# A change to a kernel

A Trainium2 kernel in raw Bass. Each change is traced through the code before it is run; then its result is given, and at the end why.

## The inputs

From the reference program:

~~~python
kernel_name = 'mk_gnn_ffn_d4_gnn_r8_af9ec4'
~~~

The reference program's inputs, by name, type and shape:

~~~text
x: float32 [384, 512]
src: int32 [6144]
dst: int32 [6144]
L0_gnn_Wv: float32 [512, 512]
L0_gnn_bv: float32 [512]
L0_gnn_Ww: float32 [1024, 1024]
L0_gnn_bw: float32 [1024]
L0_gnn_Wa: float32 [128, 1]
L0_gnn_ba: float32 [1]
L0_gnn_gamma: float32 [512]
L0_gnn_beta: float32 [512]
L1_gnn_W0: float32 [512, 512]
L1_gnn_b0: float32 [512]
L1_gnn_W1: float32 [512, 512]
L1_gnn_b1: float32 [512]
L1_gnn_W2: float32 [512, 512]
L1_gnn_b2: float32 [512]
L1_gnn_gn_weight: float32 [512]
L1_gnn_gn_bias: float32 [512]
L1_gnn_gn_mean_scale: float32 [512]
L1_ffn_w_up: float32 [256, 512]
L1_ffn_w_down: float32 [512, 256]
L2_gnn_W: float32 [512, 512]
L2_gnn_b: float32 [512]
L2_ffn_w_gating: float32 [512, 6]
L2_ffn_gamma: float32 [512]
L2_ffn_w1: float32 [6, 512, 256]
L2_ffn_w2: float32 [6, 256, 512]
L3_gnn_W_self: float32 [512, 512]
L3_gnn_W_neigh: float32 [512, 512]
L3_gnn_bias: float32 [512]
L3_gnn_gamma: float32 [512]
L3_gnn_beta: float32 [512]
L3_ffn_gate_w: float32 [64, 512]
L3_ffn_gate_b: float32 [64]
L3_ffn_w1: float32 [64, 512, 256]
L3_ffn_w3: float32 [64, 512, 256]
L3_ffn_w2: float32 [64, 256, 512]
~~~

## The kernel

This version passes the check below. Parts that the changes do not touch are left out, as marked.

~~~python
from contextlib import ExitStack
import concourse.bass as bass
from concourse import mybir
N = 384
D = 512
E = 6144
P = 128
NT = N // P
KD = D // P
ET = E // P
H = 8
HD = D // H
HW = 2 * HD
F1 = 256
E2, F2 = 6, 256
E3, F3 = 64, 256
G3, TOPG, K3 = 8, 4, 8
ROUTED_SCALE = 2.5
LN_EPS = 1e-5
EPS = 1e-5
NEG = -3.0e38
NEG_FLOOR = -1.0e37
# ... lines 23 to 29 stand in the diff
NPAIR = (E3 + NOV) // 2
NOH = 4
NSM = 3
NPR = 6
NXG = 4
f32 = mybir.dt.float32
bf16 = mybir.dt.bfloat16
f16 = mybir.dt.float16
i32 = mybir.dt.int32
u32 = mybir.dt.uint32
SRC_PART = (slice(0, P * (NT - 1)), slice(P * (NT - 1), N))
NORMS = ("1", "3", "5", "6", "6b", "7", "8")
def nth(norm, tiles):
    return NT * NORMS.index(norm) + tiles
# ... lines 44 to 46 left out
def build(nc, a, out):
    ctx = ExitStack()
    with ctx:
# ... lines 50 to 52 left out
        def S(name):
            if name not in sems:
                sems[name] = ctx.enter_context(nc.semaphore(name))
            return sems[name]
        tab_src = nc.dram_tensor("tab_src", (N, ROW), f32, kind="Internal").ap()
        tab_dst = nc.dram_tensor("tab_dst", (N, ROW), f32, kind="Internal").ap()
        score = nc.dram_tensor("score", (N * N, H), f32, kind="Internal").ap()
        tok_tab = nc.dram_tensor("tok_tab", (N, D), f32, kind="Internal").ap()
        slot_tab = nc.dram_tensor("slot_tab", (N * E3, 4), i32, kind="Internal").ap()
        pick_out = nc.dram_tensor("pick_out", (N * K3, D), f32, kind="Internal").ap()
        R1 = sb("R1", 18432)
        R2 = sb("R2", 18688)
        WK = R1[:, 15360:18432]
        x_s = sb("x_s", NT * D)
        xn_s = sb("xn_s", NT * D)
# ... lines 68 to 70 left out
        rows = sb("rows", 4 * D)
# ... lines 72 to 77 left out
        before_s = sb("before_s", 2 * P)
        ones, tri = before_s[:, 0:P], before_s[:, P:2 * P]
# ... lines 80 to 86 left out
        e_i = sb("e_i", 3 * ET, i32)
        e_f = sb("e_f", 4 * ET)
        e_h = sb("e_h", 2 * ET, f16)
        w_e = sb("w_e", ET * H)
        slot0 = sb("slot0", E3 * 4, i32)
# ... lines 92 to 96 left out
        x3 = x_s[:, :].rearrange("p (t d) -> p t d", t=NT)
        xn3 = xn_s[:, :].rearrange("p (t d) -> p t d", t=NT)
        xT = xT_s[:, :].rearrange("p (k n) -> p k n", k=KD)
        cnt = cnt_s[:, :].rearrange("p (t n) -> p t n", t=NT)
        cntI = cntI_s[:, :].rearrange("p (t n) -> p t n", t=NT)
        src_i, dst_i, row_i = (e_i[:, j * ET:(j + 1) * ET] for j in range(3))
        src_f, dst_f, key_f, dup_f = (e_f[:, j * ET:(j + 1) * ET] for j in range(4))
        src_h, dst_h = e_h[:, 0:ET], e_h[:, ET:2 * ET]
        w_e3 = w_e[:, :].rearrange("p (t h) -> p t h", h=H)
        rec4 = rec[:, :].rearrange("p (t k c) -> p t k c", t=NT, k=K3)
        def r1(o, n, **kw):
# ... lines 108 to 119 stand in the diff
        probsT = [v.rearrange("p (c n) -> p c n", c=NT) for v in
                  [xT_s[:, 0:NT * N]] + [r1(10368 + NT * N * j, NT * N) for j in range(H - 1)]]
        wbuf = [r1(3072 * j, 3072) for j in range(5)] + [R2[:, 7680 + 3072 * j:10752 + 3072 * j] for j in range(3)]
        w13 = [w[:, 0:2048].rearrange("p (k n) -> p k n", k=KD) for w in wbuf]
        w2e = [w[:, 2048:3072].rearrange("p (c n) -> p c n", c=2) for w in wbuf]
        L1W = R2[:, 0:6144].rearrange("p (l k n) -> p l k n", l=3, k=KD)
        F2W2 = R2[:, 0:6144].rearrange("p (e c n) -> p e c n", e=E2, c=2)
        F2W1 = R2[:, 6144:12288].rearrange("p (e k n) -> p e k n", e=E2, k=KD)
        L2W = R2[:, 12288:14336].rearrange("p (k n) -> p k n", k=KD)
        L3S = R2[:, 14336:16384].rearrange("p (k n) -> p k n", k=KD)
        L3N = R2[:, 16384:18432].rearrange("p (k n) -> p k n", k=KD)
        gateW = R2[:, 18432:18688].rearrange("p (k n) -> p k n", k=KD)
        B0 = 6144
        V = R2[:, B0:B0 + 1536].rearrange("p (t d) -> p t d", t=NT)
        wu = R2[:, B0 + 1536:B0 + 2560]
        wd = R2[:, B0 + 2560:B0 + 3584]
        bvr = R2[:, B0 + 3584:B0 + 4096]
        g0r = R2[:, B0 + 4096:B0 + 4608]
        b0r = R2[:, B0 + 4608:B0 + 5120]
        bwr = R2[:, B0 + 5120:B0 + 6144]
        oh = R2[:, 0:768].bitcast(bf16).rearrange("p (b s n) -> p b s n", b=2, s=2)
        attT = R1[:, 0:1536].rearrange("p (k n) -> p k n", k=KD)
        war = R2[:, 768:896]
        bar = R2[:, 896:897]
        y0 = R2[:, 1024:2560].rearrange("p (t d) -> p t d", t=NT)
        ye = R2[:, 2560:4096].rearrange("p (t d) -> p t d", t=NT)
        yr = R2[:, 4096:5632].rearrange("p (t d) -> p t d", t=NT)
        xws = WK[:, 0:1536].rearrange("p (t d) -> p t d", t=NT)
        gT = WK[:, 1536:3072].rearrange("p (k n) -> p k n", k=KD)
        y6 = R2[:, 12288:13824].rearrange("p (t d) -> p t d", t=NT)
        ye7 = R2[:, 4096:5632].rearrange("p (t d) -> p t d", t=NT)
        hid = [WK[:, 768 * j:768 * j + 768].rearrange("p (c n) -> p c n", c=2) for j in range(2)]
        xg = [R2[:, D * j:D * j + D] for j in range(NXG)]
        xeT = [R2[:, 2048 + D * j:2048 + D * j + D].rearrange("p (k n) -> p k n", k=KD) for j in range(2)]
        act = [R2[:, 3072 + F3 * j:3072 + F3 * j + F3] for j in range(2)]
        hmid = [R2[:, 3584 + F3 * j:3584 + F3 * j + F3] for j in range(2)]
        hT = [R2[:, 4096 + F3 * j:4096 + F3 * j + F3].rearrange("p (c n) -> p c n", c=2) for j in range(2)]
        ysb = [R2[:, 4608 + D * j:4608 + D * j + D] for j in range(2)]
        spread = [R2[:, 5632 + N * j:5632 + N * j + N] for j in range(NSM)]
        slot_oh = [R2[:, 16896 + N * j:16896 + N * j + N].rearrange("p (t n) -> p t n", t=NT) for j in range(NOH)]
        b2r, b3r, g3r, be3r = (rows[:, D * j:D * j + D] for j in range(4))
# ... lines 161 to 194 left out
        pb = [ctx.enter_context(nc.psum_tensor(f"bank{j}", [P, 512], f32)) for j in range(8)]
# ... lines 196 to 199 left out
        def V_(name, n):
            if name not in small:
                small[name] = sm[:, used[0]:used[0] + n]
                used[0] += n
                assert used[0] <= 1536
            return small[name]
# ... lines 206 to 208 left out
        def rest(eng, one_expert, before=None, after=None):
# ... lines 210 to 221 left out
        def _(sp):
            sp.dma_start(x3, xin.rearrange(tiles, p=P)).then_inc(S("x_loaded"), 16)
            sp.dma_start(src_i, srcd.rearrange("(p t) -> p t", p=P)).then_inc(S("edges_loaded"), 16)
            sp.dma_start(dst_i, dstd.rearrange("(p t) -> p t", p=P)).then_inc(S("edges_loaded"), 16)
            ww = a["L0_Ww"].rearrange("(c p) n -> p c n", p=P)
            sp.dma_start(Ww[:, 0:4, :], ww[:, 0:4, :]).then_inc(S("Ww_loaded_src"), 16)
            sp.dma_start(Ww[:, 4:8, :], ww[:, 4:8, :]).then_inc(S("Ww_loaded_dst"), 16)
            for row, name in ((bwr, "L0_bw"), (bvr, "L0_bv"), (g0r, "L0_gamma"), (b0r, "L0_beta"),
                              (war, "L0_Wa"), (bar, "L0_ba")):
                sp.dma_start(row, a[name].partition_broadcast(P)).then_inc(S("rows0_loaded"), 16)
            sp.dma_start(Wv, a["L0_Wv"].rearrange(chunks, p=P)).then_inc(S("Wv_loaded"), 16)
            sp.dma_start(wu.rearrange("p (k n) -> p k n", k=KD), a["L1_wu"].rearrange(chunks, p=P)).then_inc(S("bit_w_loaded"), 16)
# ... lines 234 to 254 stand in the diff
                sp.dma_start(rows[:, D * j:D * j + D], a[name].partition_broadcast(P)).then_inc(S("rows_loaded"), 16)
            sp.dma_start(gateb[:, :], a["L3_gate_b"].partition_broadcast(P)).then_inc(S("rows_loaded"), 16)
            sp.dma_start(wg, a["L2_w_gating"].rearrange(chunks, p=P)).then_inc(S("weights_loaded"), 16)
            sp.dma_start(cols[:, :], a["fcols"]).then_inc(S("rows_loaded"), 16)
            sp.dma_start(L2W, a["L2_W"].rearrange(chunks, p=P)).then_inc(S("weights_loaded"), 16)
            sp.dma_start(L3S, a["L3_self"].rearrange(chunks, p=P)).then_inc(S("weights_loaded"), 16)
            sp.dma_start(L3N, a["L3_neigh"].rearrange(chunks, p=P)).then_inc(S("weights_loaded"), 16)
            sp.dma_start(gateW, a["L3_gate_w"].rearrange(chunks, p=P)).then_inc(S("weights_loaded"), 16)
            sp.wait_ge(S("x_ready"), NT * 0 + NT)
            for l in range(3):
                sp.dma_start(L1W[:, l], a[f"L1_W{l}"].rearrange(chunks, p=P)).then_inc(S(f"L1W{l}_loaded"), 16)
# ... lines 266 to 277 left out
            for t in range(NT):
                sp.wait_ge(S("xn_ready"), nth("8", t + 1))
# ... lines 280 to 284 left out
            for e in range(E3, E3 + NOV):
                over_e = sp.value_load(over_id[0:1, e - E3:e - E3 + 1], min_val=0, max_val=E3 - 1)
                sp.wait_ge(S("y_psum"), (e - NWB) // 2 + 1)
                sp.dma_start(wbuf[e % NWB], a["L3_w"][bass.ds(over_e, 1)].rearrange("e p n -> p (e n)")).then_inc(S(f"expert_w{e % NWB}"), 16)
            def load_rest(sp, s, e, nth_):
                sp.wait_ge(S("rest_turn"), nth_)
                sp.dma_start(rest_rec[:, :], slot_tab.rearrange("(s p e) c -> s p e c", s=NT, p=P)[s, :, bass.ds(e, 1), :]).then_inc(S("rest_loaded"), 16)
                sp.dma_start(wbuf[0], a["L3_w"][bass.ds(e, 1)].rearrange("e p n -> p (e n)")).then_inc(S("rest_loaded"), 16)
            rest(sp, load_rest, lambda: sp.wait_ge(S("slots_written"), 16 * NT * K3), lambda: sp.wait_ge(S("rest_turn"), E3 * NT + 1))
            for t in range(NT):
                sp.wait_ge(S("x_ready"), NT * 7 + t + 1)
                sp.dma_start(out[P * t:P * t + P, :], x3[:, t]).then_inc(S("out_stored"), 16)
            sp.wait_ge(S("out_stored"), 16 * NT)
        @block.gpsimd
        def _(pool):
            done = [0]
            def step(ins):
                done[0] += 1
# ... lines 303 to 309 stand in the diff
            step(pool.memset(ones[:, :], 1.0))
            step(pool.affine_select(out=tri[:, :], in_=ones[:, :], compare_op=ALU.is_gt, fill=0.0, base=0,
                                    pattern=[[-1, P]], channel_multiplier=1))
            step(pool.affine_select(out=trib[:, :], in_=ones[:, :], compare_op=ALU.is_gt, fill=0.0, base=0,
                                    pattern=[[1, P]], channel_multiplier=-1))
            step(pool.tensor_copy(identb[:, :], ident[:, :]))
            step(pool.tensor_copy(onesb[:, :], ones[:, :]))
            step(pool.iota(iota_h[:, :], pattern=[[1, N]], base=0, channel_multiplier=0, **imprecise))
            step(pool.iota(iota64[:, :], pattern=[[1, E3]], base=0, channel_multiplier=0, **imprecise))
            step(pool.iota(fall48[:, :], pattern=[[0, 3], [-1, 16]], base=16, channel_multiplier=0, **imprecise))
            step(pool.memset(tri8[:, :], 1.0))
            t8 = tri8[:, :].rearrange("p (g m) -> p g m", g=G3)
            step(pool.affine_select(out=t8, in_=t8, compare_op=ALU.is_gt, fill=0.0, base=0,
                                    pattern=[[1, G3], [-1, G3]], channel_multiplier=0))
            s4 = slot0[:, :].rearrange("p (e c) -> p e c", c=4)
            for c, value in enumerate((N, N * K3, 0, 0)):
                pool.memset(s4[:, :, c], value).then_inc(S("no_token_ready"), 1)
            step(pool.memset(rec[:, :], 0))
            step(pool.iota(iota_m[:, :], pattern=[[1, N]], base=-N, channel_multiplier=0, **imprecise))
            step(pool.iota(tok_w4[:, :, :, 0], pattern=[[P, NT], [0, E3]], base=-N, channel_multiplier=1, **imprecise))
            step(pool.iota(over_tw4[:, :, :, 0], pattern=[[P, NT], [0, NOV]], base=-N, channel_multiplier=1, **imprecise))
            step(pool.memset(V_("zero", 1), 0.0))
# ... lines 332 to 359 stand in the diff
                gather_dst(t)
            for t in range(ET):
# ... lines 362 to 369 stand in the diff
            for j, w in enumerate((wu, wd)):
                q = wq[:, 1024 * j:1024 * j + 1024]
                step(pool.tensor_scalar(q, w, half_sc[:, j:j + 1], None, ALU.is_gt))
                step(pool.tensor_scalar(w, w, half_sc[:, 2 + j:3 + j], None, ALU.is_lt))
                pool.tensor_tensor(out=q, in0=q, in1=w, op=ALU.subtract).then_inc(S("wq_ready"), 1)
            pool.wait_ge(S("shifter_in_ready"), 1)
            for t in range(NT):
                pool.tensor_tensor(out=x3[:, t, :], in0=x3[:, t, :], in1=xn3[:, t, :], op=ALU.add).then_inc(S("shifter_added"), 1)
            pool.wait_ge(S("x_ready"), NT * 6)
            for j in range(NXG):
                pool.memset(xg[j], 0.0).then_inc(S("xg_cleared"), 1)
            pool.wait_ge(S("tokens_stored"), 16 * NT)
            pool.wait_ge(S("xg_cleared"), NXG)
            def gather_tokens(i):
# ... lines 384 to 387 left out
                pool.indirect_dma_start(out=xg[j], out_offset=None, in_=tok_tab[:, :],
                                        in_offset=bass.IndirectOffsetOnAxis(ap=slot_tok[:, i:i + 1], axis=0),
                                        bounds_check=N - 1, oob_is_err=False).then_inc(S(f"tokens_gathered{j}"), 16)
# ... lines 391 to 394 left out
            def scatter_records():
                pool.wait_ge(S("slots_filled"), 16 * NT)
                for t in range(NT):
                    pool.wait_ge(S("picks_ready"), t + 1)
                    for k in range(K3):
                        c = t * K3 + k
                        pool.indirect_dma_start(out=slot_tab[:, :], out_offset=bass.IndirectOffsetOnAxis(ap=pick_row[:, c:c + 1], axis=0),
                                                in_=rec4[:, t, k, :], in_offset=None, bounds_check=N * E3 - 1,
                                                oob_is_err=False).then_inc(S("slots_written"), 16)
# ... lines 404 to 406 left out
            def move_rest(pool, s, e, nth_):
                pool.wait_ge(S("rest_loaded"), nth_ * 32)
                hold(0)
                pool.indirect_dma_start(out=xg[0], out_offset=None, in_=tok_tab[:, :],
                                        in_offset=bass.IndirectOffsetOnAxis(ap=rest_rec[:, 0:1], axis=0),
                                        bounds_check=N - 1, oob_is_err=False).then_inc(S("rest_gathered"), 16)
# ... lines 413 to 416 left out
        def _(pe):
            def transposes(norm, t, src=xn3):
                pe.wait_ge(S("xn_ready"), nth(norm, t + 1))
                for k in range(KD):
                    last = pe.transpose(pb[t][:, P * k:P * k + P], src[:, t, P * k:P * k + P], ident[:, :])
                return last
            def project(t, bank, lhsT, rhs, cols_=slice(0, 512), chunks_=range(KD)):
                for k in chunks_:
                    last = pe.matmul(pb[bank][:, cols_], lhsT[:, k, P * t:P * t + P], rhs[:, k, :],
                                     start=(k == chunks_[0]), stop=(k == chunks_[-1]))
                return last
            pe.wait_ge(S("consts_ready"), 1)
# ... lines 429 to 446 stand in the diff
            pe.wait_ge(S("dst_half_ready"), 2 * NT)
            for e in range(ET):
                if e % 4 == 0:
                    g = e // 4
                    if g >= 2:
                        pe.wait_ge(S("dup_used"), g)
                    for j in range(4):
                        o = pb[6 + g % 2][:, P * j:P * j + P]
                        pe.matmul(o, src_h[:, e + j:e + j + 1].to_broadcast([P, P]), ident16[:, 0:P], start=True, stop=False)
                        last = pe.matmul(o, dst_h[:, e + j:e + j + 1].to_broadcast([P, P]), ident16[:, P:2 * P], start=False, stop=True)
                    last.then_inc(S("key_psum"), 1)
                if e % 4 == 2 and e // 4 < NT:
                    project(e // 4, 3 + e // 4, xT, Wv).then_inc(S("V_psum"), 1)
                pe.wait_ge(S("onehot_ready"), e + 1)
                for s in range(NT):
                    last = pe.matmul(pb[s][:, 0:N], oh[:, e % 2, 0, P * s:P * s + P], oh[:, e % 2, 1, :],
                                     start=(e == 0), stop=(e == ET - 1))
# ... lines 464 to 466 left out
            for t in range(NT):
                for s in range(NT):
                    pe.matmul(pb[6][:, t:t + 1], cnt[:, s, P * t:P * t + P], ones[:, 0:1], start=(s == 0), stop=(s == NT - 1))
            for s in range(NT):
                pe.matmul(pb[7][:, 0:N], ones[:, :], cnt[:, s, :], start=(s == 0), stop=(s == NT - 1))
            pe.wait_ge(S("bit_abs_ready"), 2)
            pe.matmul(pb[6][:, 8:10], ones[:, :], V_("wabs", 2), start=True, stop=True).then_inc(S("deg_psum"), 1)
# ... lines 474 to 514 left out
            for l in range(3):
                pe.wait_ge(S(f"L1W{l}_loaded"), 16)
                if l == 0:
                    for t in range(NT):
                        pe.wait_ge(S("xT_ready"), nth("3", t + 1))
                        project(t, 3 + t, xT, L1W[:, l]).then_inc(S("hw_psum"), 1)
                else:
                    for k in range(KD):
                        pe.wait_ge(S("hT_ready"), KD * (l - 1) + k + 1)
                        for t in range(NT):
                            last = pe.matmul(pb[3 + t][:, :], xT[:, k, P * t:P * t + P], L1W[:, l, k, :], start=(k == 0), stop=(k == KD - 1))
# ... lines 526 to 533 left out
            for k in range(KD):
                pe.wait_ge(S("hT_ready"), 2 * KD + k + 1)
                for t in range(NT):
                    last = pe.transpose(pb[3 + t][:, P * k:P * k + P], xT[:, k, P * t:P * t + P], ident[:, :])
# ... lines 538 to 566 left out
            for t in range(NT):
                pe.wait_ge(S("xT_ready"), nth("5", t + 1))
                project(t, 3 + t, xT, L2W).then_inc(S("hw5_psum"), 1)
# ... lines 570 to 580 left out
            for t in range(NT):
                pe.wait_ge(S("xT_ready"), nth("6", t + 1))
                for k in range(KD):
                    last = pe.matmul(pb[6][:, 8 * t:8 * t + E2], xT[:, k, P * t:P * t + P], wg[:, k, :], start=(k == 0), stop=(k == KD - 1))
# ... lines 585 to 588 left out
            pe.wait_ge(S("xT_ready"), nth("6b", NT))
            def hidden6(e):
                for c in range(2):
# ... lines 592 to 594 left out
                    for k in range(KD):
                        last = pe.matmul(pb[j % 3][:, 0:N], F2W1[:, e, k, P * c:P * c + P], xT[:, k, :], start=(k == 0), stop=(k == KD - 1))
# ... lines 597 to 619 left out
            pe.wait_ge(S("xT_ready"), nth("7", NT))
            for t in range(NT):
                for k in range(KD):
                    pe.matmul(pb[t][:, :], xT[:, k, P * t:P * t + P], L3S[:, k, :], start=(k == 0), stop=False)
# ... lines 624 to 632 left out
            for t in range(NT):
                pe.wait_ge(S("xT_ready"), nth("8", t + 1))
                for k in range(KD):
                    last = pe.matmul(pb[3][:, E3 * t:E3 * t + E3], xT[:, k, P * t:P * t + P], gateW[:, k, :], start=(k == 0), stop=(k == KD - 1))
# ... lines 637 to 740 left out
        def _(act_):
            def copy_T(norm, t):
                act_.wait_ge(S("xT_psum"), nth(norm, t + 1))
                act_.activation(xT[:, :, P * t:P * t + P], pb[t][:, :].rearrange("p (k n) -> p k n", k=KD), ACT.Copy).then_inc(S("xT_ready"), 1)
# ... lines 745 to 750 left out
                    if n_ < len(values) - 1:
                        last.then_inc(S("early_roots"), 1)
                if len(values) > 1:
                    act_.wait_ge(S("early_roots"), len(values) - 1)
                last.then_inc(S("root_ready"), 1)
            def row_roots():
                for t in range(NT):
                    roots((V_("rstd", 3)[:, t:t + 1], V_("mv", 6)[:, 2 * t + 1:2 * t + 2], LN_EPS))
            row_roots()
            for t in range(NT):
                copy_T("1", t)
# ... lines 762 to 770 stand in the diff
                    own = prod[t % 2][:, P * h:P * h + P]
                    act_.activation(own, own, ACT.Copy, accum_out=w_e3[:, t, h:h + 1]).then_inc(S("heads_summed"), 1)
            def copy_attended(part, h):
                unit = H * part + h
                act_.wait_ge(S("attended_psum"), unit + 1)
                own = slice(HD * (h % 2), HD * (h % 2) + HD)
                act_.activation(attT[own, h // 2, SRC_PART[part]], pb[3 + unit % 3][own, SRC_PART[part]], ACT.Copy).then_inc(S("attended_ready"), 1)
            for u in range(NT * H):
                i, h = divmod(u, H)
                if i == NT - 1:
                    act_.wait_ge(S("probsT_psum"), H + h + 1)
                    act_.activation(probsT[h][:, :, P:2 * P], pb[(H + h) % 3][:, 0:N].rearrange("p (c n) -> p c n", c=NT), ACT.Copy).then_inc(S("middle_probsT_ready"), 1)
# ... lines 783 to 787 left out
                act_.activation(probs[u % NPR], mt[i][:, :, h], ACT.Exp, bias=V_("nmax", 24)[:, u:u + 1],
                                accum_out=V_("psum_", 24)[:, u:u + 1]).then_inc(S("probs_ready"), 1)
# ... lines 790 to 802 left out
            for l in range(3):
                act_.wait_ge(S("hw_psum"), NT * l + 2)
                act_.activation(xws[:, 1, :], pb[4][:, :], ACT.Copy, scale=V_("dinv", 3)[:, 1:2]).then_inc(S("hw_ready"), 1)
                for k in range(KD):
                    act_.wait_ge(S("scaled_ready"), KD * l + k + 1)
                    act_.activation(gT[:, k, :], gT[:, k, :], ACT.Relu, bias=bcol[l][:, k:k + 1],
                                    accum_out=V_("gsum", 4)[:, k:k + 1]).then_inc(S("relu_ready"), 1)
                    act_.wait_ge(S("shift_ready"), KD * l + k + 1)
                    act_.activation(sq_scr[:, :], gT[:, k, :], ACT.Square, bias=V_("nshift", 4)[:, k:k + 1],
                                    accum_out=V_("gsq", 4)[:, k:k + 1]).then_inc(S("square_ready"), 1)
# ... lines 813 to 816 left out
            for t in range(NT):
                act_.wait_ge(S("xqT_psum"), t + 1)
                act_.activation(xqT[:, :, P * t:P * t + P], pbh[t][:, 0:512].rearrange("p (k n) -> p k n", k=KD), ACT.Copy).then_inc(S("xqT_ready"), 1)
            for t in range(NT):
                act_.wait_ge(S("hqT_psum"), t + 1)
                act_.activation(hqT[:, :, P * t:P * t + P], pbh[t][:, 0:256].rearrange("p (k n) -> p k n", k=2), ACT.Copy).then_inc(S("hqT_ready"), 1)
# ... lines 823 to 829 left out
            for t in (0, 2):
                act_.wait_ge(S("xT_psum"), nth("6b", t + 1))
                act_.wait_ge(S("gate6_psum"), 1)
                for k in range(KD):
                    last = act_.activation(xT[:, k, P * t:P * t + P], pb[t][:, P * k:P * k + P], ACT.Copy, scale=bcol[6][:, k:k + 1])
                last.then_inc(S("xT_ready"), 1)
            act_.wait_ge(S("raw6_ready"), 1)
            for t in range(NT):
                act_.activation(V_("ex6", 24)[:, 8 * t:8 * t + E2], V_("raw6", 24)[:, 8 * t:8 * t + E2], ACT.Exp,
                                bias=V_("nm6", 3)[:, t:t + 1], accum_out=V_("es6", 3)[:, t:t + 1]).then_inc(S("ex6_ready"), 1)
# ... lines 840 to 855 left out
            def copy_hT(i):
# ... lines 857 to 859 left out
                act_.activation(hT[i % 2], pb[6][:, 0:F3].rearrange("p (c n) -> p c n", c=2), ACT.Copy).then_inc(S("hT8_ready"), 1)
# ... lines 861 to 865 left out
            def evacuate(i):
# ... lines 867 to 869 left out
                act_.activation(ysb[i % 2], pb[7][:, :], ACT.Copy).then_inc(S("ye_ready"), 1)
# ... lines 871 to 877 left out
            def evacuate_rest(act_, s, e, nth_):
                act_.wait_ge(S("rest_psum"), nth_ * 4 - 3)
                act_.activation(xeT[0], pb[3][:, :].rearrange("p (k n) -> p k n", k=KD), ACT.Copy).then_inc(S("rest_evacuated"), 1)
# ... lines 881 to 883 left out
                act_.activation(hT[0], pb[6][:, 0:F3].rearrange("p (c n) -> p c n", c=2), ACT.Copy).then_inc(S("rest_evacuated"), 1)
                act_.wait_ge(S("rest_psum"), nth_ * 4)
                act_.activation(ysb[0], pb[7][:, :], ACT.Copy).then_inc(S("rest_evacuated"), 1)
            rest(act_, evacuate_rest)
        @block.vector
        def _(dve):
            issued = [0]
            def go(ins):
                issued[0] += 1
                return ins.then_inc(S("dve_step"), 1)
            def settle():
                dve.wait_ge(S("dve_step"), issued[0])
            def one(ins):
                go(ins)
                settle()
            def bc(ap, shape):
                return ap.to_broadcast(shape)
            ts, tt, stt = dve.tensor_scalar, dve.tensor_tensor, dve.scalar_tensor_tensor
# ... lines 902 to 905 left out
            def roots(ins):
                asked[0] += 1
                ins.then_inc(S("root_asked"), 1)
                settle()
# ... lines 910 to 917 left out
            def scaled_norm(y, scr, gamma, produce):
                for t in range(NT):
                    produce(t)
                    settle()
# ... lines 922 to 924 left out
                    go(stt(scr[:, t, :], y[:, t, :], mv[:, t, 0:1], gamma, ALU.subtract, ALU.mult))
                dve.wait_ge(S("root_ready"), asked[0])
                go(dve.reciprocal(rstd, rstd))
            def add_norm(scr):
                def add(t):
                    settle_but(0)
                    stt(x3[:, t, :], scr[:, t, :], rstd[:, t:t + 1], x3[:, t, :], ALU.mult, ALU.add).then_inc(S("x_ready"), 1)
                return add
            def layernorm(src, dst, norm=None, produce=None, produced=None):
# ... lines 934 to 956 left out
                if norm is None:
                    settle()
                else:
                    dve.wait_ge(S("xn_ready"), nth(norm, NT))
# ... lines 961 to 963 left out
            go(dve.tensor_copy(src_f, src_i))
            go(dve.tensor_copy(dst_f, dst_i))
            go(dve.tensor_copy(src_h, src_i))
            go(dve.tensor_copy(dst_h, dst_i))
            settle()
            one(stt(key_f, src_f, float(N), dst_f, ALU.mult, ALU.add))
# ... lines 970 to 973 left out
            settle()
# ... lines 975 to 979 left out
            settle()
            heads = "p (h c) -> p h c"
            waL3 = bc(waL[:, None, :], [P, H // 2, P])
            def linear_part(row, half, ready, bias=None):
                own, o = lsc[:, D * half:D * half + D].rearrange(heads, h=H // 2), 2 * D + H // 2 * half
                share = row[:, o:o + H // 2]
                one(tt(own, row[:, D * half:D * half + D].rearrange(heads, h=H // 2), waL3, ALU.mult))
                if bias is None:
                    ins = dve.tensor_reduce(share, own, AX, ALU.add)
                else:
                    one(dve.tensor_reduce(share, own, AX, ALU.add))
                    ins = ts(share, share, bias, None, ALU.add)
                ins.then_inc(ready, 1)
# ... lines 993 to 1013 stand in the diff
                go(ts(oh[:, t % 2, 0, :], iota_h[:, :], src_f[:, t:t + 1], None, ALU.is_equal))
                ts(oh[:, t % 2, 1, :], iota_h[:, :], dst_f[:, t:t + 1], None, ALU.is_equal).then_inc(S("onehot_ready"), 1)
                settle()
                if t % 4 == 0:
                    g = t // 4
# ... lines 1019 to 1033 stand in the diff
                if t % 4 == 3 and t // 4 < NT:
                    v = t // 4
                    dve.wait_ge(S("V_psum"), v + 1)
                    tt(V[:, v, :], pb[3 + v][:, :], bvr, ALU.add).then_inc(S("V_ready"), 1)
                if t == 16:
# ... lines 1039 to 1047 stand in the diff
                stt(prod[t % 2].rearrange(heads, h=H), ga[j][:, 0:2 * D].rearrange(heads, h=H), 0.0, bc(waR[:, None, :], [P, H, P]),
                    ALU.max, ALU.mult).then_inc(S("prod_ready"), 1)
                if t:
                    add_linear(t - 1)
            add_linear(ET - 1)
            dve.wait_ge(S("onehot_used"), ET)
            for s in range(NT):
                go(dve.tensor_copy(cnt[:, s, :], pb[s][:, 0:N]))
            settle()
            go(dve.tensor_copy(cntI_s[:, :], cnt_s[:, :]))
            outdeg = V_("outdeg", 3)
            go(dve.tensor_reduce(outdeg, cnt, AX, ALU.add))
            settle()
            for s in range(NT):
                go(tt(cntI[:, s, P * s:P * s + P], cntI[:, s, P * s:P * s + P], ident[:, :], ALU.add))
            settle()
# ... lines 1064 to 1091 left out
            go(ts(wsc, pb[6][:, 8:10], 1.0 / (D * F1), EPS, ALU.mult, ALU.max))
            settle()
# ... lines 1094 to 1103 left out
            settle()
# ... lines 1105 to 1108 left out
            for t in range(NT):
# ... lines 1110 to 1112 left out
                go(stt(yr[:, t, :], y0[:, t, :], 0.0, xn3[:, t, :], ALU.max, ALU.add))
# ... lines 1114 to 1120 left out
            for t in range(NT):
                go(stt(first[:, t, :], xn3[:, t, 64:112], 0.5, fall48[:, :], ALU.is_gt, ALU.mult))
            settle()
# ... lines 1124 to 1126 left out
            one(stt(idx, far, 0.0, idx, ALU.is_gt, ALU.mult))
# ... lines 1128 to 1143 left out
            settle()
# ... lines 1145 to 1147 left out
            settle()
# ... lines 1149 to 1152 left out
            settle()
# ... lines 1154 to 1156 left out
            settle()
            go(tt(res, leftf, rightf, ALU.add))
            go(ts(amp, amp, 2.0, None, ALU.mult))
            settle()
# ... lines 1161 to 1163 left out
            settle()
# ... lines 1165 to 1167 left out
            settle()
            for t in range(NT):
                for o, nib in ((0, rlo), (16, rhi)):
                    go(ts(first[:, t, o:o + 16], iota64[:, 0:16], nib[:, t:t + 1], amp[:, t:t + 1], ALU.is_equal, ALU.mult))
            settle()
# ... lines 1173 to 1181 left out
            def shift(l, k):
                dve.wait_ge(S("relu_ready"), KD * l + k + 1)
                stt(nshift[:, k:k + 1], gsum[:, k:k + 1], -1.0 / N, bcol[5][:, k:k + 1], ALU.mult, ALU.mult).then_inc(S("shift_ready"), 1)
            def graph_norm(l, k):
# ... lines 1186 to 1189 left out
                one(stt(add, nshift[:, k:k + 1], m, bcol[4][:, k:k + 1], ALU.mult, ALU.add))
                ts(xT[:, k, :], gT[:, k, :], m, add, ALU.mult, ALU.add).then_inc(S("hT_ready"), 1)
# ... lines 1192 to 1208 left out
            def quantise(v3, m, scale, q3, top_ready, f):
# ... lines 1210 to 1215 left out
                settle()
                for t in range(NT):
                    go(ts(v3[:, t, :], v3[:, t, :], ROUND, 127.0, ALU.subtract, ALU.min))
                settle()
                for t in range(NT):
                    ts(q3[:, t, :], v3[:, t, :], -128.0, None, ALU.max).then_inc(top_ready, 1)
            quantise(xn3, amax, xsc, xq, S("xq_ready"), D)
# ... lines 1223 to 1227 left out
            settle()
# ... lines 1229 to 1237 left out
            def add_bit_linear(t):
                dve.wait_ge(S("down_bit_psum"), t + 1)
                stt(x3[:, t, :], pb[3 + t][:, :], isc[:, t:t + 1], x3[:, t, :], ALU.mult, ALU.add).then_inc(S("x_ready"), 1)
# ... lines 1241 to 1251 left out
            for k in range(KD):
                if k == 0:
                    dve.wait_ge(S("gate6_psum"), 1)
                    dve.wait_ge(S("xT_psum"), nth("6b", 2))
                ins = ts(xT[:, k, P:2 * P], pb[1][:, P * k:P * k + P], bcol[6][:, k:k + 1], None, ALU.mult)
            ins.then_inc(S("xT_ready"), 1)
# ... lines 1258 to 1266 left out
            for t in range(NT):
# ... lines 1268 to 1276 left out
                settle()
                one(ts(gm6[:, 8 * t:8 * t + 8], iota64[:, 0:8], idx[:, t:t + 1], den6[:, t:t + 1], ALU.is_equal, ALU.mult))
            def add_expert6(e, t):
# ... lines 1280 to 1283 left out
                stt(x3[:, t, :], pb[(3, 4, 5, 7)[j % 4]][:, :], gm6[:, 8 * t + e:8 * t + e + 1], x3[:, t, :],
# ... lines 1285 to 1306 left out
            settle()
# ... lines 1308 to 1313 left out
            one(tt(ti, other, own, ALU.is_equal))
# ... lines 1315 to 1322 left out
            for t in range(NT):
# ... lines 1324 to 1326 left out
                go(dve.match_replace(replaced[:, t, :], v8, masked[:, t, :], NEG))
            settle()
            go(dve.tensor_copy(idx8f, smi[:, 0:24]))
            go(ts(WK[:, 1088:1280], WK[:, 896:1088], -2e38, None, ALU.is_lt))
            settle()
# ... lines 1332 to 1338 left out
            settle()
# ... lines 1340 to 1342 left out
            go(stt(place1[:, :, :], ps3, 1.0, picked[:, :, :], ALU.add, ALU.mult))
            settle()
            dve.tensor_copy(load_s[:, :], pb[7][:, E3 * NT:E3 * NT + E3]).then_inc(S("place_used"), 1)
            dve.wait_ge(S("place_used"), 1)
            def onehots(i):
                if i >= NOH:
                    dve.wait_ge(S("slots_psum"), i - NOH + 1)
                for h in range(2):
                    e = 2 * i + h
                    for t in range(NT):
                        if e < E3:
                            ts(slot_oh[i % NOH][:, t, CAP * h:CAP * h + CAP], iota_h[:, 1:CAP + 1], place1[:, t, e:e + 1], None, ALU.is_equal).then_inc(S("slot_onehot"), 1)
                        else:
                            ts(slot_oh[i % NOH][:, t, CAP * h:CAP * h + CAP], iota_h[:, CAP + 1:2 * CAP + 1], over_place3[:, t, e - E3:e - E3 + 1], None, ALU.is_equal).then_inc(S("slot_onehot"), 1)
# ... lines 1357 to 1371 left out
            def spread_slots(i):
# ... lines 1373 to 1375 left out
                ts(spread[i % NSM], iota_m[:, :], slot_f[:, 2 * i:2 * i + 1], slot_f[:, 2 * i + 1:2 * i + 2], ALU.is_equal, ALU.mult).then_inc(S("spread_ready"), 1)
# ... lines 1377 to 1389 left out
            def choose_overfull():
                one(tt(mine, bc(rank_b[:, None, :], [P, NOV, E3]), bc(iota64[:, 0:NOV, None], [P, NOV, E3]), ALU.is_equal))
# ... lines 1392 to 1398 left out
                settle()
# ... lines 1400 to 1432 left out
            def find_picks():
# ... lines 1434 to 1440 left out
                for t in range(NT):
                    go(stt(place[:, t, :], place1[:, t, :], float(E3), iota64[:, :], ALU.mult, ALU.add))
                settle()
                one(ts(place[:, :, :], place[:, :, :], -float(E3), None, ALU.add))
                one(tt(place[:, :, :], place[:, :, :], mine[:, 0:NT, :], ALU.add))
                for t in range(NT):
                    for k in range(K3):
                        c = K3 * t + k
                        go(stt(scr8[:, k, :], iota64[:, :], idx8f[:, c:c + 1], place[:, t, :], ALU.is_equal, ALU.mult, accum_out=pick_row_f[:, c:c + 1]))
                        go(stt(mine[:, k, :], iota64[:, :], idx8f[:, c:c + 1], tok_w4[:, t, :, 1], ALU.is_equal, ALU.mult, accum_out=recf[:, t, k, 2:3]))
                    settle()
                    dve.tensor_copy(pick_row[:, K3 * t:K3 * t + K3], pick_row_f[:, K3 * t:K3 * t + K3]).then_inc(S("picks_ready"), 1)
            rest_tok = V_("rest_tok", 1)
            def gate_rest(dve, s, e, nth_):
# ... lines 1455 to 1457 left out
                ts(spread[0], iota_h[:, 0:N], rest_tok, rest_rec[:, 2:3].bitcast(f32), ALU.is_equal, ALU.mult).then_inc(S("rest_spread"), 1)
# ... lines 1459 to 1464 left out
def kernel(x, src, dst, **w):
# ... lines 1466 to 1471 left out
    arrays = {
# ... lines 1473 to 1482 left out
        "L3_w": np.concatenate([
            np.concatenate([g["L3_ffn_w1"], g["L3_ffn_w3"]], axis=2).reshape(E3, KD, P, 2 * F3).transpose(0, 2, 1, 3).reshape(E3, P, KD * 2 * F3),
            g["L3_ffn_w2"].reshape(E3, 2, P, D).transpose(0, 2, 1, 3).reshape(E3, P, 2 * D)], axis=2),
        "fcols": np.concatenate([col(g[k]) for k in (
            "L1_gnn_b0", "L1_gnn_b1", "L1_gnn_b2", "L1_gnn_gn_weight", "L1_gnn_gn_bias", "L1_gnn_gn_mean_scale",
            "L2_ffn_gamma")], axis=1),
# ... lines 1489 to 1492 left out
    out = nc.dram_tensor("out", (N, D), f32, kind="ExternalOutput").ap()
# ... lines 1494 to 1496 left out
~~~

## The check

Each version is built for the chip and then run in the instruction-level simulator with its race detector on. The run must end, and the outputs must be finite and agree with the reference within bounds. A version can fail by a data race, a semaphore race, a deadlock, NaN or inf, wrong values, a read of memory that it has not written, or a refusal by the build. The simulator fills memory that was never written with NaN and refuses most reads of bytes that still belong to an earlier tile.

## Change 1, to the kernel above

~~~diff
--- before.py
+++ after.py
@@ -23,7 +23,8 @@
 ROUND = 1.5 * 2.0 ** 23
 SLOPE = 0.01
 ROW = 2 * D + H
-NGA = 6
+NGF = 13
+NGD = 6
 NWB = 8
 CAP = 64
 NOV = 8
@@ -108,12 +109,12 @@
             return R1[:, o:o + n]
         Ww = r1(0, 8192).rearrange("p (c n) -> p c n", c=8)
         Wv = r1(8192, 2048).rearrange("p (k n) -> p k n", k=KD)
-        ab = [r1(16320 + ROW * j, ROW) for j in range(2)]
-        ga = [r1(10240 + ROW * j, ROW) for j in range(NGA - 2)] + ab
-        gd = [r1(ROW * j, ROW) for j in range(NGA)]
-        lsc = r1(14400, 1024)
-        dup_s = R2[:, 1024:2048]
-        prod = [lsc, r1(ROW * NGA, 1024)]
+        dup_s = R2[:, 1024:1536]
+        prod = [R2[:, 1536:2560], r1(ROW * NGD, 1024)]
+        lsc = prod[0]
+        ab = [R2[:, 2560 + ROW * j:2560 + ROW * j + ROW] for j in range(NT)]
+        ga = [r1(10240 + ROW * j, ROW) for j in range(7)] + [R2[:, 12288 + ROW * j:12288 + ROW * j + ROW] for j in range(6)]
+        gd = [r1(ROW * j, ROW) for j in range(NGD)]
         mt = [r1(3072 * j, 3072).rearrange("p (n h) -> p n h", h=H) for j in range(NT)]
         probs = [r1(9216 + N * j, N) for j in range(3)] + [R2[:, 5632 + N * j:5632 + N * j + N] for j in (0,)] + [
             R2[:, 11264 + N * j:11264 + N * j + N] for j in range(2)]
@@ -234,21 +235,16 @@
             sp.dma_start(wd.rearrange("p (k n) -> p k n", k=2), a["L1_wd"].rearrange(chunks, p=P)).then_inc(S("bit_w_loaded"), 16)
             for t in range(NT):
                 sp.wait_ge(S("src_rows_ready"), 2 * t + 2)
-                sp.dma_start(tab_src[P * t:P * t + P, :], ab[0]).then_inc(S("src_rows_stored"), 16)
+                sp.dma_start(tab_src[P * t:P * t + P, :], ab[t]).then_inc(S("src_rows_stored"), 16)
+            for t in range(NT):
                 sp.wait_ge(S("dst_rows_ready"), 2 * t + 2)
-                sp.dma_start(tab_dst[P * t:P * t + P, :], ab[1]).then_inc(S("dst_rows_stored"), 16)
-                if t == 0:
-                    sp.wait_ge(S("no_token_ready"), 5)
-                    fill = score.rearrange("n h -> (n h)").rearrange("(q p c) -> q p c", p=P, c=1024)
-                    for q in range(9):
-                        sp.dma_start(fill[q], ga[0][:, 0:1024]).then_inc(S("score_filled"), 16)
-                    sp.wait_ge(S("no_token_ready"), 5)
-                    slots = slot_tab.rearrange("(s p e) c -> s p (e c)", s=NT, p=P)
-                    for q in range(NT):
-                        sp.dma_start(slots[q], slot0[:, :]).then_inc(S("slots_filled"), 16)
+                sp.dma_start(tab_dst[P * t:P * t + P, :], ab[t]).then_inc(S("dst_rows_stored"), 16)
+            sp.wait_ge(S("no_token_ready"), 5)
+            slots = slot_tab.rearrange("(s p e) c -> s p (e c)", s=NT, p=P)
+            for q in range(NT):
+                sp.dma_start(slots[q], slot0[:, :]).then_inc(S("slots_filled"), 16)
             sp.wait_ge(S("V_ready"), NT)
-            for j in range(2):
-                sp.wait_ge(S(f"scores_stored{j}"), 8 * ET)
+            sp.wait_ge(S("scores_stored"), 16 * ET)
             for i in range(NT):
                 sp.dma_start(mt[i], score[N * P * i:N * P * (i + 1), :].rearrange("(p n) h -> p n h", p=P)).then_inc(S(f"read_back{i}"), 16)
             for j, name in enumerate(("L2_b", "L3_bias", "L3_gamma", "L3_beta")):
@@ -303,7 +299,11 @@
                 ins.then_inc(S("pool_step"), 1)
                 pool.wait_ge(S("pool_step"), done[0])
             imprecise = dict(allow_small_or_imprecise_dtypes=True)
-            pool.memset(ga[0], NEG).then_inc(S("no_token_ready"), 1)
+            pool.memset(ga[NGF - 1], NEG).then_inc(S("no_token_ready"), 1)
+            pool.wait_ge(S("no_token_ready"), 1)
+            fill = score.rearrange("n h -> (n h)").rearrange("(q p c) -> q p c", p=P, c=1024)
+            for q in range(9):
+                pool.dma_start(fill[q], ga[NGF - 1][:, 0:1024]).then_inc(S("score_filled"), 16)
             step(pool.memset(ident[:, :], 0.0))
             step(pool.affine_select(out=ident[:, :], in_=ident[:, :], compare_op=ALU.not_equal, fill=1.0, base=0,
                                     pattern=[[-1, P]], channel_multiplier=1))
@@ -332,28 +332,29 @@
             step(pool.iota(rec4[:, :, :, 0], pattern=[[P, NT], [0, K3]], base=0, channel_multiplier=1))
             pool.iota(rec4[:, :, :, 1], pattern=[[P * K3, NT], [1, K3]], base=0, channel_multiplier=K3).then_inc(S("consts_ready"), 1)
             pool.wait_ge(S("edge_idx_ready"), 1)
-            pool.wait_ge(S("score_filled"), 16 * 9)
             pool.wait_ge(S("src_rows_stored"), 16 * NT)
             def gather_src(t):
-                j = t % NGA
-                if t >= NGA:
-                    pool.wait_ge(S("w_ready"), t - NGA + 1)
+                j = t % NGF
+                if t == NGF - 1:
+                    pool.wait_ge(S("score_filled"), 16 * 9)
+                if t >= NGF:
+                    pool.wait_ge(S("rows_added"), t - NGD + 1)
                 pool.indirect_dma_start(out=ga[j], out_offset=None, in_=tab_src[:, :],
-                                        in_offset=bass.IndirectOffsetOnAxis(ap=src_i[:, t:t + 1], axis=0)).then_inc(S(f"edge_rows{j}"), 16)
+                                        in_offset=bass.IndirectOffsetOnAxis(ap=src_i[:, t:t + 1], axis=0)).then_inc(S("first_src_rows") if t < NGF else S(f"edge_rows{t % NGD}"), 16)
             def gather_dst(t):
-                j = t % NGA
-                if t >= NGA:
-                    pool.wait_ge(S("rows_added"), t - NGA + 1)
+                j = t % NGD
+                if t >= NGD:
+                    pool.wait_ge(S("rows_added"), t - NGD + 1)
                 pool.indirect_dma_start(out=gd[j], out_offset=None, in_=tab_dst[:, :],
                                         in_offset=bass.IndirectOffsetOnAxis(ap=dst_i[:, t:t + 1], axis=0)).then_inc(S(f"edge_rows{j}"), 16)
             def scatter_score(t):
                 pool.wait_ge(S("w_ready"), t + 1)
-                if t >= 2:
-                    pool.wait_ge(S(f"scores_stored{t % 2}"), 16 * (t // 2))
+                if t:
+                    pool.wait_ge(S("scores_stored"), 16 * t)
                 pool.indirect_dma_start(out=score[:, :], out_offset=bass.IndirectOffsetOnAxis(ap=row_i[:, t:t + 1], axis=0),
                                         in_=w_e3[:, t, :], in_offset=None, bounds_check=N * N - 1,
-                                        oob_is_err=False).then_inc(S(f"scores_stored{t % 2}"), 16)
-            for t in range(4):
+                                        oob_is_err=False).then_inc(S("scores_stored"), 16)
+            for t in range(NGF):
                 gather_src(t)
             pool.wait_ge(S("dst_rows_stored"), 16 * NT)
             for t in range(4):
@@ -362,8 +363,9 @@
                 if t >= 1:
                     scatter_score(t - 1)
                 if t + 4 < ET:
+                    gather_dst(t + 4)
+                if NGF <= t + 4 < ET:
                     gather_src(t + 4)
-                    gather_dst(t + 4)
             scatter_score(ET - 1)
             pool.wait_ge(S("half_sc_ready"), 1)
             half_sc = V_("half_sc", 4)
@@ -429,18 +431,19 @@
             for t in range(NT):
                 transposes("1", t).then_inc(S("xT_psum"), 1)
             for t in range(NT):
-                for b in range(4):
-                    half = b % 2
-                    rows_ready = S("src_half_ready") if b < 2 else S("dst_half_ready")
-                    if t == 0 and half == 0:
-                        pe.wait_ge(S("Ww_loaded_src") if b < 2 else S("Ww_loaded_dst"), 16)
-                    if b == 3 and t == 0:
-                        pe.wait_ge(S("xT_ready"), nth("1", NT))
-                    pe.wait_ge(S("xT_ready"), nth("1", t + 1))
+                if t == 0:
+                    pe.wait_ge(S("Ww_loaded_src"), 16)
+                pe.wait_ge(S("xT_ready"), nth("1", t + 1))
+                for half in range(2):
                     if t:
-                        pe.wait_ge(rows_ready, 2 * (t - 1) + half + 1)
-                    w = Ww[:, 4 * (b // 2):4 * (b // 2) + 4, D * half:D * half + D]
-                    project(t, (3, 4, 5, 0)[b], xT, w).then_inc(S("src_rows_psum") if b < 2 else S("dst_rows_psum"), 1)
+                        pe.wait_ge(S("src_half_ready"), 2 * (t - 1) + half + 1)
+                    project(t, 3 + half, xT, Ww[:, 0:4, D * half:D * half + D]).then_inc(S("src_rows_psum"), 1)
+            pe.wait_ge(S("Ww_loaded_dst"), 16)
+            for t in range(NT):
+                for half in range(2):
+                    if t:
+                        pe.wait_ge(S("dst_half_ready"), 2 * (t - 1) + half + 1)
+                    project(t, (5, 0)[half], xT, Ww[:, 4:8, D * half:D * half + D]).then_inc(S("dst_rows_psum"), 1)
             pe.wait_ge(S("edge_idx_ready"), 1)
             pe.wait_ge(S("Wv_loaded"), 16)
             pe.wait_ge(S("src_half_ready"), 2 * NT)
@@ -762,9 +765,7 @@
             for t in range(NT):
                 for half in range(2):
                     act_.wait_ge(S("src_rows_psum"), 2 * t + half + 1)
-                    if t and half == 0:
-                        act_.wait_ge(S("src_rows_stored"), 16 * t)
-                    act_.activation(ab[0][:, D * half:D * half + D], pb[3 + half][:, :], ACT.Copy).then_inc(S("src_half_ready"), 1)
+                    act_.activation(ab[t][:, D * half:D * half + D], pb[3 + half][:, :], ACT.Copy).then_inc(S("src_half_ready"), 1)
             for t in range(ET):
                 act_.wait_ge(S("prod_ready"), t + 1)
                 for h in range(H):
@@ -993,21 +994,19 @@
             for t in range(NT):
                 for half in range(2):
                     dve.wait_ge(S("src_half_ready"), 2 * t + half + 1)
-                    if t:
-                        dve.wait_ge(S("src_rows_stored"), 16 * t)
-                    linear_part(ab[0], half, S("src_rows_ready"))
+                    linear_part(ab[t], half, S("src_rows_ready"))
+            for t in range(NT):
+                dve.wait_ge(S("src_rows_stored"), 16 * NT)
                 for half in range(2):
                     dve.wait_ge(S("dst_rows_psum"), 2 * t + half + 1)
-                    if t:
-                        dve.wait_ge(S("dst_rows_stored"), 16 * t)
-                    tt(ab[1][:, D * half:D * half + D], pb[(5, 0)[half]][:, :], bwr[:, D * half:D * half + D], ALU.add).then_inc(S("dst_half_ready"), 1)
+                    tt(ab[t][:, D * half:D * half + D], pb[(5, 0)[half]][:, :], bwr[:, D * half:D * half + D], ALU.add).then_inc(S("dst_half_ready"), 1)
                     dve.wait_ge(S("dst_half_ready"), 2 * t + half + 1)
-                    linear_part(ab[1], half, S("dst_rows_ready"), bar)
+                    linear_part(ab[t], half, S("dst_rows_ready"), bar)
             dup_scr = dup_s
-            wabs, dup0_f = V_("wabs", 2), V_("dup0_f", ET // 4)
+            wabs = V_("wabs", 2)
             def add_linear(t):
                 dve.wait_ge(S("heads_summed"), H * (t + 1))
-                tt(w_e3[:, t, :], w_e3[:, t, :], ga[t % NGA][:, 2 * D:ROW], ALU.add).then_inc(S("w_ready"), 1)
+                tt(w_e3[:, t, :], w_e3[:, t, :], ga[t % NGF][:, 2 * D:ROW], ALU.add).then_inc(S("w_ready"), 1)
             for t in range(ET):
                 if t >= 2:
                     dve.wait_ge(S("onehot_used"), t - 1)
@@ -1019,15 +1018,8 @@
                     dve.wait_ge(S("key_psum"), g + 1)
                     keys = pb[6 + g % 2]
                     for j in range(4):
-                        e = t + j
-                        lo = P * (j - 1) if j else 0
-                        go(stt(dup_scr[:, 256 * j:256 * j + P * (j + 1) - lo], keys[:, lo:P * (j + 1)], key_f[:, e:e + 1],
-                               before_s[:, 0:2 * P] if j else tri, ALU.is_equal, ALU.mult, accum_out=dup_f[:, e:e + 1]))
-                    if g:
-                        go(stt(dup_scr[:, P:2 * P], pb[7 - g % 2][:, 3 * P:4 * P], key_f[:, t:t + 1], ones,
-                               ALU.is_equal, ALU.mult, accum_out=dup0_f[:, g:g + 1]))
-                        settle()
-                        go(tt(dup_f[:, t:t + 1], dup_f[:, t:t + 1], dup0_f[:, g:g + 1], ALU.add))
+                        go(stt(dup_scr[:, P * j:P * j + P], keys[:, P * j:P * j + P], key_f[:, t + j:t + j + 1],
+                               tri, ALU.is_equal, ALU.mult, accum_out=dup_f[:, t + j:t + j + 1]))
                     settle()
                     stt(row_i[:, t:t + 4], dup_f[:, t:t + 4], 262144.0, key_f[:, t:t + 4], ALU.mult, ALU.add).then_inc(S("dup_used"), 1)
                     dve.wait_ge(S("dup_used"), g + 1)
@@ -1039,9 +1031,11 @@
                     dve.wait_ge(S("bit_w_loaded"), 32)
                     dve.tensor_reduce(wabs[:, 0:1], wu, AX, ALU.add, apply_absolute_value=True).then_inc(S("bit_abs_ready"), 1)
                     dve.tensor_reduce(wabs[:, 1:2], wd, AX, ALU.add, apply_absolute_value=True).then_inc(S("bit_abs_ready"), 1)
-                j = t % NGA
-                dve.wait_ge(S(f"edge_rows{j}"), 32 * (t // NGA + 1))
-                tt(ga[j], ga[j], gd[j], ALU.add).then_inc(S("rows_added"), 1)
+                j = t % NGF
+                if t == 0:
+                    dve.wait_ge(S("first_src_rows"), 16 * NGF)
+                dve.wait_ge(S(f"edge_rows{t % NGD}"), 16 * sum(1 if e < NGF else 2 for e in range(t % NGD, t + 1, NGD)))
+                tt(ga[j], ga[j], gd[t % NGD], ALU.add).then_inc(S("rows_added"), 1)
                 dve.wait_ge(S("rows_added"), t + 1)
                 if t >= 2:
                     dve.wait_ge(S("heads_summed"), H * (t - 1))
~~~

### Trace

1. The diff, in order.
   - Constants: `NGA = 6` becomes `NGF = 13` and `NGD = 6`.
   - Layout: `prod[0]` (also `lsc`), three `ab` rows and six of thirteen `ga` rows move to R2; `dup_s`, already there, shrinks to 512 columns. Seven `ga` rows stay in R1.
   - SP: stores from `ab[t]`, all source rows and then all destination rows. The score fill leaves SP, and the read-back waits on one `scores_stored`.
   - Pool: memset of `ga[12]`, nine fill DMAs, new gather waits, `first_src_rows`, serial scatters.
   - PE: source projections on banks 3 and 4 come before destination projections on banks 5 and 0.
   - ACT: writes `ab[t]` without a store wait.
   - DVE: split row loops, duplicate test inside one tile only, new `edge_rows` counts.

2. Layout, in columns, with ROW = 1032.
   - R2: `oh` 0-768, `war`/`bar` 768-897, `dup_s` 1024-1536, `prod[0]` 1536-2560, `ab` 2560-5656, V 6144-7680, `wu`/`wd` 7680-9728, rows up to `bwr` 9728-12288, `ga[7..12]` 12288-18480. The tensor has 18688 columns.
   - R1: `gd` 0-6192, `prod[1]` 6192-7216, Wv 8192-10240, `ga[0..6]` 10240-17464, out of 18432.
   - No two of these that live together overlap, except Ww (0-8192) with `gd` and `prod[1]`. Destination gathers wait `dst_rows_stored` at 48, which follows the last use of Ww, and `prod[1]` is first written at t = 1. Lines 161 to 194, which may name further views, are left out.

3. Can the fill source be overwritten, or the fill land after a scatter? Pool memsets `ga[12]`, waits `no_token_ready` 1, and issues nine DMAs of 128 x 1024 values. 9 x 131072 = 1179648 = N*N*H, so the table is covered. The only increment issued before that wait is the memset's, and four slot memsets later bring the total to the 5 that SP expects. `if t == NGF - 1: pool.wait_ge(S("score_filled"), 16 * 9)` runs in the initial `range(NGF)` loop, before the gather into `ga[12]` and before any scatter. All nine completions are required, so sharing the semaphore hides nothing.

4. Source projection. For (t, half), PE waits `src_half_ready` 2(t-1)+half+1 before rewriting bank 3+half. At t = 1, half 0 that is 1, the copy of bank 3; at t = 2, half 1 it is 4, the second copy of bank 4. ACT writes each `ab[t]` once here, so the removed store wait has nothing left to protect. DVE waits 2t+half+1 before reading that half and fills the last 8 columns in two shares. SP waits 2t+2, so all 1032 columns exist.

5. Destination projection. Bank 0 held a transpose; the t = 2 source trip has already waited for all three `xT_ready`. Bank reuse waits `dst_half_ready` 2(t-1)+half+1. DVE first waits `src_rows_stored` at 48, the full total, before overwriting any `ab`. SP reaches those stores with only source work behind them, and PE's source work needs nothing of the destination work, so no cycle forms. One-hot matmuls on bank 0 wait `dst_half_ready` 6, and V's banks wait both totals.

6. Is `lsc` reused too early? The reduce of source half 0 is not settled itself. The next half's `one(tt(...))` follows it on the same strict FIFO engine and is waited on before the low half is rewritten. The high half is likewise separated by the next trip's low-half `one`. Each is write-after-read, not a read of fresh data. The old destination part rewrote the low half at the same distance. `prod[0]` is first rewritten in the edge loop after further settles.

7. Edge row counts. `first_src_rows` receives 13 gathers and is waited at 208, the total. `edge_rows{t%6}` gets 16 per destination gather, plus 16 per source gather from 13 on.
   - t = 0: one term, 16.
   - t = 12: e = 0, 6, 12, giving 48.
   - t = 13: e = 1, 7, 13, giving 1+1+2 = 4, or 64; issued are three destination gathers and one source.
   - t = 47: e = 5, 11, then 17, 23, 29, 35, 41, 47, giving 14 or 224; eight destination and six source gathers match.

8. Can a later gather fill an earlier wait? `gather_dst(t)` waits `rows_added` t-5, so row t-6 on the same semaphore is already consumed. `gather_src(t)` for t >= 13 uses the same bound. At t = 13 both wait for 8, so row 7 is added. No foreign increment can stand in.

9. Is `ga` free at reuse? `gather_src(13)` rewrites `ga[0]`. `rows_added` 8 does not name the last reader, `add_linear(0)`, but it comes with row 7's add, later on DVE, and so covers it. In the Pool loop trip 9, `scatter_score(8)` precedes it and waits `w_ready` 9, so `add_linear(0)` has completed. At t = 47, trip 43 waits `w_ready` 43, while the slot's previous user is row 34, needing 35. The product read of each row precedes its `w_ready` through `heads_summed`. The reader `ga[t % NGF]` uses the same slot.

10. Progress. At Pool trip t, rows through t+3 have been issued. `scatter_score(t-1)` needs `add_linear(t-1)`, run in DVE trip t after row t, which is issued. `gather_dst(t+4)` needs `rows_added` t-1, already met. Before the loop, the thirteen source gathers need only `edge_idx_ready`, the stored source rows and the fill. The tail `add_linear(ET - 1)` releases the last scatter.

11. Scatter safety and the reduced duplicate test. Scatter t waits `scores_stored` 16t, so exactly one is in flight; SP's 768 is the total. Duplicates across tiles therefore write in sequence, and equal (source, destination) pairs compute equal scores. Inside a tile, `tri` keeps p > f, flagging every later copy. A flagged key gains at least 262144, above 147455, and is dropped by `bounds_check`. For many copies the fp32 rounding cannot bring it back in range. `dup_s` needs 4 x 128 = 512 columns, its size. The removed cross-bank read also removes `dup0_f`; PE still waits `dup_used` g before rewriting bank 6+g%2.

12. Later owners of the moved memory. L2W, L3S, L3N and gateW land on `ga[7..12]` after SP's `scores_stored` 768, which follows every `w_ready`. L1W covers `ab` and `prod[0]`, after the first `x_ready` group. The `mt` loads over `gd` and `prod[1]` follow the same 768. Whether left-out lines use R1 15424-16320 or R2 12288-18480 early cannot be decided from the printed code.

13. Every printed hazard closes. The riskiest new access is the gather into a recycled `ga` slot; its own wait on `rows_added` closes it, and so does `pool.wait_ge(S("w_ready"), t + 1)` in the preceding scatter. What remains is an unseen view or wait under an old name. The forecast is a pass.

Verdict before the run: it passes the check (chance of passing: 84 in 100).

### Result

The version passed the check.

## Why change 1 passed

A near version failed with a data race:

~~~text
RaceCondition: Single-core race (core 0)
WRITE(score) without proper synchronization with prior op WRITE(score) that updates scores_stored to 32, but this WRITE only waited on scores_stored >= 0. Both are SDMA packets (numbered per (queue, engine) ring, over the whole run, in the order their producers registered them): prior is packet #29 on SWDGE queue 0 (qPoolDynamic) engine 8; current is packet #31 on SWDGE queue 0 (qPoolDynamic) engine 8: same ring (engine 8), but no packet from #29 up to (not including) #31 carries DMB or WB, and a bit on the later packet itself orders nothing before it. Remedy: DMB or WB on the earlier packet ( [cut]
[cut]
~~~

From that version to this one:

~~~diff
--- before.py
+++ after.py
@@ -350,4 +350,6 @@
             def scatter_score(t):
                 pool.wait_ge(S("w_ready"), t + 1)
+                if t:
+                    pool.wait_ge(S("scores_stored"), 16 * t)
                 pool.indirect_dma_start(out=score[:, :], out_offset=bass.IndirectOffsetOnAxis(ap=row_i[:, t:t + 1], axis=0),
                                         in_=w_e3[:, t, :], in_offset=None, bounds_check=N * N - 1,
~~~

The place most easily broken is the pair of changes to duplicate edges. The old test compared each tile of 128 edges with itself and with the previous tile: `before_s[:, 0:2 * P]`, plus `dup0_f` across groups. Repeats in neighbouring tiles were thus sent out of bounds, which is what allowed alternate scatters on `scores_stored{t % 2}` to overlap. The new test uses only `tri` on the tile's own 128 keys, so consecutive scatters may name the same row of `score`.

`if t: pool.wait_ge(S("scores_stored"), 16 * t)` now covers that. Scatter t starts only after all t earlier ones have landed, and SP reads back after 16 * 48 = 768. The near version lacks exactly these two lines. Its message names WRITE(score) against a prior WRITE(score) that brings `scores_stored` to 32, with a wait of only 0; the prior is therefore scatter 1, the later one likely scatter 2. Both packets are on one ring.

The deciding rule is on the DMA page of the Trainium skill: two DMAs through the same engine are not ordered, and the completion semaphore is the ordering available. The message agrees.

On a chip. No chip run of this version is shown, and a pass in the simulator leaves that open.

The trace in hindsight. The forecast was right. Step 11 decided it: it saw both the narrowed duplicate test and the wait "16t, so exactly one is in flight". It did not say that the old test also covered the previous tile, which is what protected the old two-way overlap. Step 13 ranked the recycled `ga` slot as riskiest; that access is closed by `w_ready`, as step 9 counted, but the near run broke at the scatter instead. Steps 2 and 12 left doubts about unprinted views and waits; the pass settles them for the simulator only.

To carry over. When a duplicate filter is narrowed, check which overlapping scatters it had kept disjoint, and that a wait for each earlier scatter's full completion count now orders them, since sharing one DMA ring does not.
